# A change to a kernel

A Trainium2 kernel in raw Bass. Each change is traced through the code before it is run; then its result is given, and at the end why.

## The inputs

From the reference program:

~~~python
kernel_name = 'mk_flamingo_gated_d1_seqx_r4_f5b802'
~~~

The reference program's inputs, by name, type and shape:

~~~text
x: float32 [4, 512, 512]
ctx_512: float32 [4, 512, 128]
g_xattn: float32 [1]
g_ffn: float32 [1]
L0_xattn_Wq: float32 [128, 128]
L0_xattn_Wk: float32 [128, 128]
L0_xattn_gamma_raw: float32 []
L0_ffn_gate_w: float32 [8, 512]
L0_ffn_w1: float32 [8, 1024, 512]
L0_ffn_w2: float32 [8, 512, 1024]
L0_ffn_w3: float32 [8, 1024, 512]
~~~

## The kernel

This version passes the check below. Parts that the changes do not touch are left out, as marked.

~~~python
from contextlib import ExitStack
import concourse.bass as bass
from concourse import mybir
F32 = mybir.dt.float32
F32R = mybir.dt.float32r
BF16 = mybir.dt.bfloat16
I8 = mybir.dt.int8
I32 = mybir.dt.int32
U32 = mybir.dt.uint32
ALU = mybir.AluOpType
ACT = mybir.ActivationFunctionType
AX = mybir.AxisListType
P = 128
B, N, D = 4, 512, 512
TOKENS = B * N
TB = N // P
TILES = B * TB
HALF = TILES // 2
KTH = int(N * 0.3)
SIM_SCALE = 1.0 / (32.0 ** 0.5 * 4.0)
EPS = 1e-5
XBUFS = 3
SOON = 2
EARLY = 2
E, I = 8, 1024
DC = D // P
IC = I // P
COLS = 512
REGION = TOKENS + P
META = D
# ... lines 31 to 37 stand in the diff
BIG = 3.0e38
MOST_BLOCKS = 2 * TOKENS // P + E
def build(nc, x, ctxT, wq_rows, wk_rows, gateT, weights, gains, out):
    routed = nc.dram_tensor("routed", (E * REGION, ROW), F32).ap()
    x_tiles = x.rearrange("(b i p) d -> b p i d", p=P, i=TB)
    out_tiles = out[0:TOKENS, :].rearrange("(b i p) d -> b p i d", p=P, i=TB)
    w_groups = weights.rearrange("e p (q n) -> e q p n", q=GROUPS)
    stack = ExitStack()
    with stack:
        def sb(name, shape, dt=F32, on=stack):
            return on.enter_context(nc.sbuf_tensor(name, shape, dt))
        def sem(name):
            return stack.enter_context(nc.semaphore(name))
        raw = sb("raw", [P, GROUPS, OPS * OPW])
        w_hi = [sb(f"w{q}_hi", [P, OPS, OPW], F32R) for q in range(2)]
        w_lo = [sb(f"w{q}_lo", [P, OPS, OPW], F32R) for q in range(2)]
        ident = sb("ident", [P, P])
# ... lines 55 to 59 left out
        y_row = sb("y_row", [P, 1], I32)
        no_shift = sb("no_shift", [P, 1], I32)
        early_blocks = sb("early_blocks", [P, 1], I32)
# ... lines 63 to 75 stand in the diff
        gain_in = sb("gain_in", [P, 3], F32, part1)
# ... lines 77 to 83 stand in the diff
        rsqrt_pow = sb("rsqrt_pow", [P, TB], F32, part1)
        low = sb("low", [P, TILES, 2], F32, part1)
        high = sb("high", [P, TILES, 2], F32, part1)
        probe = [sb(f"probe{k}", [P, TILES, 2], F32, part1) for k in range(2)]
# ... lines 88 to 97 left out
        rank8 = sb("rank8", [P, TILES, 8], F32, part1)
        pick = sb("pick", [P, TILES, 8], F32, part1)
        thr = sb("thr", [P, TILES], F32, part1)
        settled = sb("settled", [P, 1], F32, part1)
# ... lines 102 to 108 stand in the diff
        ln_s = sb("ln_s", [P, B, TB], F32, part1)
        ln_o = sb("ln_o", [P, 2, B, TB], F32, part1)
        score = sb("score", [P, TB, E], F32, part1)
        best = sb("best", [P, TB, 8], F32, part1)
        best_at = sb("best_at", [P, TB, 8], U32, part1)
        best_f = sb("best_f", [P, TB, 2], F32, part1)
        lead = sb("lead", [P, TB, 2], F32, part1)
# ... lines 116 to 119 left out
        mask = sb("mask", [P, TB, E], BF16, part1)
        before = sb("before", [P, B + 1, E], BF16, part1)
# ... lines 122 to 141 left out
        h = sb("h", [P, 2, COLS])
        y = sb("y", [P, D])
# ... lines 144 to 150 stand in the diff
        IN_WORK = (4096 + TB * ROW + 2 * D) // N
        masked = [work[:, N * k:N * (k + 1)] for k in range(IN_WORK)]
        masked += [rows_own[:, :, :].rearrange("p i n -> p (i n)")[:, N * k:N * (k + 1)] for k in range(TILES - IN_WORK)]
        below = [raw[:, 2, TB * D + 128 * k:TB * D + 128 * (k + 1)].bitcast(I8) for k in range(TILES)]
# ... lines 155 to 167 stand in the diff
        settled_ps = bank[6][0:1, 64:65]
        wqk_in, gate_in, gain_in_s = sem("wqk_in"), sem("gate_in"), sem("gain_in_s")
        ctx_in = [sem(f"ctx_in{b}") for b in range(B)]
        x_in = [sem(f"x_in{k}") for k in range(XBUFS)]
        raw_in = [sem(f"raw_in{q}") for q in range(GROUPS)]
        raw_in_0 = [sem(f"raw_in_0_{q}") for q in range(GROUPS)]
        hi_in = [sem(f"hi_in{q}") for q in range(2)]
        consts = sem("consts")
        wqk_mm, wqk_set = sem("wqk_mm"), sem("wqk_set")
        qk_mm, qk_out, sim_mm, sim_out = sem("qk_mm"), sem("qk_out"), sem("sim_mm"), sem("sim_out")
        sim_moments, sd_set = sem("sim_moments"), sem("sd_set")
# ... lines 179 to 192 stand in the diff
        table_set, pool_step = sem("table_set"), sem("pool_step")
        hi_set = [sem(f"hi_set{q}") for q in range(GROUPS)]
        lo_set = [sem(f"lo_set{q}") for q in range(GROUPS)]
        xtile_free, y_out = sem("xtile_free"), sem("y_out")
        xtile_in, xT_mm, xhi_set, xT_set = sem("xtile_in"), sem("xT_mm"), sem("xhi_set"), sem("xT_set")
        gate_mm, piece_done = [sem("gate_mm0"), sem("gate_mm1")], [sem(f"piece_done{q}") for q in range(GROUPS)]
        silu_set, h_set = [sem("silu_set0"), sem("silu_set1")], [sem("h_set0"), sem("h_set1")]
        hT_mm, hhi_set = [sem("hT_mm0"), sem("hT_mm1")], [sem("hhi_set0"), sem("hhi_set1")]
        hT_set = [sem("hT_set0"), sem("hT_set1")]
        y_set, y_added = sem("y_set"), sem("y_added")
# ... lines 203 to 210 left out
        def _(sp):
            sp.dma_start(wq[:, :], wq_rows).then_inc(wqk_in, 16)
            sp.dma_start(wk[:, :], wk_rows).then_inc(wqk_in, 16)
            for b in range(B):
                sp.dma_start(ctx_sb[:, b, :], ctxT[:, b, :]).then_inc(ctx_in[b], 16)
# ... lines 216 to 223 stand in the diff
                sp.dma_start(out_tiles[b], xb[k][:, :, :]).then_inc(x1_stored[k], 16)
                if b + XBUFS < B:
                    sp.wait_ge(x1_stored[k], 16)
                    sp.wait_ge(rows_set, TB * (b + 1))
                    sp.dma_start(xb[k][:, :, :], x_tiles[b + XBUFS]).then_inc(x_in[k], 16)
# ... lines 229 to 232 left out
            def fill_up(e, done):
                at = entry(sp, 4, e, 0, E * REGION - P)
                sp.dma_start(routed[bass.ds(at, P), :], pad[:, :]).then_inc(done, 16)
# ... lines 236 to 266 left out
        def _(pool):
            nc.gpsimd.memset(half_pow[:, :], 0.5)
            nc.gpsimd.memset(rsqrt_pow[:, :], -0.5)
            nc.gpsimd.memset(ident[:, :], 0.0)
            nc.gpsimd.memset(no_shift[:, :], 0)
            nc.gpsimd.memset(upper[:, :], 1.0)
            nc.gpsimd.memset(ones_b[:, :], 1.0)
# ... lines 274 to 279 stand in the diff
            nc.gpsimd.iota(token_no[:, :], [[P, TILES]], 0, 1)
            pool.drain()
            nc.gpsimd.affine_select(out=ident[:, :], in_=ident[:, :], compare_op=ALU.not_equal, fill=1.0,
# ... lines 283 to 287 left out
            nc.gpsimd.memset(small[:, 0:1], 0.0).then_inc(consts, 1)
            pool.wait_ge(consts, 1)
            pool.dma_start(out[TOKENS:TOKENS + P, :], pad[:, 0:D]).then_inc(y_added, 16)
            for half in range(2):
# ... lines 292 to 315 stand in the diff
                    for k in range(2):
                        nc.gpsimd.indirect_dma_start(
                            routed, bass.IndirectOffsetOnAxis(ap=place_i[:, b, i, k:k + 1], axis=0),
                            rows[b][:, i, :], None, bounds_check=E * REGION - 1, oob_is_err=True,
# ... lines 320 to 345 stand in the diff
            pool.wait_ge(table_set, 1)
            pool.wait_ge(y_added, 16)
            for k in range(XBUFS):
                pool.wait_ge(x1_stored[k], 16 * len(range(k, B, XBUFS)))
# ... lines 350 to 358 left out
            with pool.Fori(0, E - 1) as e:
                for q in range(GROUPS):
                    pool.wait_ge(lo_set[q], OPS * e + OPS)
# ... lines 362 to 367 left out
        def _(pe):
            pe.wait_ge(wqk_in, 32)
            nc.tensor.matmul(bank[7][:, 0:P], wq[:, :], wk[:, :], start=True, stop=True).then_inc(wqk_mm, 1)
            def project(b):
                pe.wait_ge(ctx_in[b], 16)
                nc.tensor.matmul(bank[4 + b % 2][:, :], wqk[:, :], ctx_sb[:, b, :], start=True, stop=True).then_inc(qk_mm, 1)
# ... lines 374 to 376 left out
            for b in range(B):
                pe.wait_ge(qk_out, b + 1)
                for i in range(TB):
                    if b > 0:
                        pe.wait_ge(sim_out, TB * (b - 1) + i + 1)
# ... lines 382 to 440 stand in the diff
            def three(out_ap, hi, lo, hi_w, lo_w, start, stop):
                nc.tensor.matmul(out_ap, hi, hi_w, start=start, stop=False)
                nc.tensor.matmul(out_ap, lo, hi_w, start=False, stop=False)
                return nc.tensor.matmul(out_ap, hi, lo_w, start=False, stop=stop)
            def transpose_x(n):
                pe.wait_ge(xtile_in, n * 16)
                for c in range(DC):
                    last = nc.tensor.transpose(bank[X_BANK][:, c * P:(c + 1) * P], xtile[:, c * P:(c + 1) * P], ident[:, :])
                last.then_inc(xT_mm, 1)
            def first_layer(s, which, c):
                into = (GATE if which == 0 else UP)[s]
                cols = slice(which * COLS, (which + 1) * COLS)
                last = three(bank[into][:, :], xT_hi[:, c, :], xT_lo[:, c, :], w_hi[s][:, c, cols], w_lo[s][:, c, cols],
                             c == 0, c == DC - 1)
                if c == DC - 1 and which == 0:
                    last.then_inc(gate_mm[s], 1)
                return last
            def transpose_h(s):
                for c in range(DC):
                    last = nc.tensor.transpose(bank[H_BANK[s]][:, c * P:(c + 1) * P], h[:, s, c * P:(c + 1) * P], ident[:, :])
                last.then_inc(hT_mm[s], 1)
            def second_layer(chunks):
                for k in chunks:
                    s, cols = k // DC, slice(k % DC * P, (k % DC + 1) * P)
                    w_cols = slice(k % 2 * COLS, (k % 2 + 1) * COLS)
                    last = three(bank[Y_BANK][:, :], hT_hi[:, s, cols], hT_lo[:, s, cols], w_hi[2][:, k // 2, w_cols],
# ... lines 467 to 506 left out
        def _(act):
# ... lines 508 to 515 left out
            def projected(b):
# ... lines 517 to 519 left out
                nc.scalar.activation(QT[b % 2], bank[4 + b % 2][:, :], ACT.Copy).then_inc(qk_out, 1)
            def similar(b):
                for i in range(TB):
                    act.wait_ge(sim_mm, b * TB + i + 1)
                    nc.scalar.activation(S[:, b * TB + i, :], bank[i][:, :], ACT.Copy).then_inc(sim_out, 1)
            def count(half, k):
                act.wait_ge(probe_set[half], k + 1)
                for n in range(ON_VECTOR, HALF):
                    t = half * HALF + n
                    last = nc.scalar.activation(signs[half * (HALF - ON_VECTOR) + n - ON_VECTOR], S[:, t, :], ACT.Sign,
                                                bias=probe[k % 2][:, t, 0:1], scale=-1.0, accum_out=act_sum[:, t:t + 1])
                last.then_inc(act_counted[half], 1)
            projected(0)
            projected(1)
            similar(0)
            projected(2)
# ... lines 536 to 543 stand in the diff
                    count(0, k + 1)
            def count_masked(t):
                return nc.scalar.activation(below[t], masked[t], ACT.Sign, bias=small[:, 6:7], scale=1.0,
                                            accum_out=act_sum[:, t:t + 1])
# ... lines 548 to 604 stand in the diff
                act.wait_ge(xT_mm, n)
                nc.scalar.activation(xT_hi[:, :, :], bank[X_BANK][:, :].rearrange("p (c n) -> p c n", c=DC), ACT.Copy).then_inc(xhi_set, 1)
            def silu(s, nth):
                act.wait_ge(gate_mm[s], nth)
                nc.scalar.activation(act_g[:, s, :], bank[GATE[s]][:, :], ACT.Silu).then_inc(silu_set[s], 1)
            def h_high(s, nth):
                act.wait_ge(hT_mm[s], nth)
                nc.scalar.activation(hT_hi[:, s, :], bank[H_BANK[s]][:, :], ACT.Copy).then_inc(hhi_set[s], 1)
# ... lines 613 to 615 left out
            act.wait_ge(raw_in_0[2], 16)
# ... lines 617 to 621 left out
            with act.Fori(0, E) as e:
                change = entry(act, 2, e, 0, 1 << 20)
                arrived = act.snap(e * 16 + 16)
                with blocks(act, e) as g:
                    nth = act.snap(g + 1)
                    with act.If(g == change):
                        done = [act.snap(g * OPS + j + 1) for j in range(OPS)]
# ... lines 629 to 654 left out
        def _(dve):
            V = nc.vector
# ... lines 657 to 674 stand in the diff
                    V.bn_stats(sim_stats[:, b, i, :], S[:, TB * b + i, :])
            def sim_spread(half):
                dve.drain()
                for t in range(half * HALF, (half + 1) * HALF):
                    last = V.bn_aggr(sim_mv[:, t, :], sim_stats[:, t // TB, t % TB, :])
                last.then_inc(sim_moments, 1)
            V.memset(low[:, :, 1], 296.6)
            V.memset(high[:, :, 1], 58.9)
            def first_probes(half):
                ts = slice(half * HALF, (half + 1) * HALF)
                dve.wait_ge(sd_set, half + 1)
                V.scalar_tensor_tensor(probe[0][:, ts, 0], sim_sd[:, ts], 0.5, sim_mv[:, ts, 0], ALU.mult, ALU.add).then_inc(probe_set[half], 1)
# ... lines 687 to 692 stand in the diff
                    V.tensor_scalar(flags[n], S[:, t, :], probe[k % 2][:, t, 0:1], None, ALU.is_ge, ALU.add,
                                    accum_out=probe[k % 2][:, t, 1:2])
            def all_counts(half, k):
                dve.wait_ge(act_counted[half], k + 1)
# ... lines 697 to 709 left out
            def second_probes(half):
                ts = slice(half * HALF, (half + 1) * HALF)
                all_counts(half, 0)
                V.scalar_tensor_tensor(frac[:, :], probe[0][:, ts, 1], -AIM, slope[:, ts], ALU.add, ALU.mult)
                dve.drain()
                V.tensor_tensor(probe[1][:, ts, 0], probe[0][:, ts, 0], frac[:, :], ALU.add).then_inc(probe_set[half], 1)
                tighten(half, 0)
            def next_probes(half, k):
                ts = slice(half * HALF, (half + 1) * HALF)
                all_counts(half, k)
                tighten(half, k)
                V.tensor_tensor(span[:, :, :], low[:, ts, :], high[:, ts, :], ALU.subtract)
                dve.drain()
                V.reciprocal(inv[:, :], span[:, :, 1])
                dve.drain()
                V.scalar_tensor_tensor(frac[:, :], low[:, ts, 1], -AIM, inv[:, :], ALU.add, ALU.mult)
                dve.drain()
                V.scalar_tensor_tensor(frac[:, :], frac[:, :], 0.95, span[:, :, 0], ALU.min, ALU.mult)
# ... lines 728 to 752 stand in the diff
            V.tensor_tensor(c1, tanh_x, small[:, 1:2], ALU.subtract)
# ... lines 754 to 769 stand in the diff
            V.copy_predicated(last_probe[:, :, 0], in_window[:, :], high[:, :, 0])
            dve.drain()
            V.memset(small[:, 6:7], BIG / 4).then_inc(probe_final, 1)
            dve.drain()
            for pair in range(TILES // 4):
                tiles = range(pair * 4, pair * 4 + 4)
# ... lines 776 to 778 left out
                for t in tiles:
                    V.tensor_tensor(masked[t], masked[t], S[:, t, :], ALU.add).then_inc(masked_set, 1)
                dve.drain()
                for t in tiles:
                    V.max(top8[:, t, :], masked[t]).then_inc(top8_set, 1)
            dve.wait_ge(all_counted, 1)
# ... lines 785 to 813 left out
            V.memset(small[:, 3:4], 0.0).then_inc(thr_set, 1)
            dve.drain()
            def mask_A(b):
                dve.wait_ge(sig_set, b + 1)
                for i in range(TB):
                    t = b * TB + i
                    last = V.scalar_tensor_tensor(A[b % 2][:, i, :], S[:, t, :], thr[:, t:t + 1], A[b % 2][:, i, :],
                                                  ALU.is_ge, ALU.mult)
# ... lines 822 to 844 stand in the diff
                V.tensor_tensor(chosen[:, :, :, :], expert_no[:, :, :, :], best_f[:, :, :].unsqueeze(3).to_broadcast([P, TB, 2, E]), ALU.is_equal)
                dve.drain()
                V.tensor_tensor(mask[:, :, :], chosen[:, :, 0, :], chosen[:, :, 1, :], ALU.add)
                V.tensor_reduce(mask_sum[:, :], chosen[:, :, :, :].rearrange("p i k e -> p e (i k)"), AX.X, ALU.add)
                dve.drain()
                V.tensor_tensor(before[:, b + 1, :], before[:, b, :], mask_sum[:, :], ALU.add).then_inc(mask_set, 1)
# ... lines 851 to 886 left out
                    V.tensor_copy(table[0:1, :], table_f[0:1, :]).then_inc(table_set, 1)
                if b == SOON - 1:
# ... lines 889 to 911 stand in the diff
                V.tensor_copy(meta_next[:, :], xtile[:, META:META + E])
                V.tensor_copy(token_next[:, :], xtile[:, ROW - 1:ROW].bitcast(I32)).then_inc(xtile_free, 1)
                V.tensor_tensor(xT_lo[:, :, :], bank[X_BANK][:, :].rearrange("p (c n) -> p c n", c=DC), xT_hi[:, :, :].bitcast(F32),
                                ALU.subtract).then_inc(xT_set, 1)
# ... lines 916 to 920 left out
            def product(s, nth, ups):
                dve.wait_ge(silu_set[s], nth)
                dve.wait_ge(piece_done[s], ups)
                V.tensor_tensor(h[:, s, :], bank[UP[s]][:, :], act_g[:, s, :], ALU.mult).then_inc(h_set[s], 1)
# ... lines 925 to 989 left out
~~~

## The check

Each version is built for the chip and then run in the instruction-level simulator with its race detector on. The run must end, and the outputs must be finite and agree with the reference within bounds. A version can fail by a data race, a semaphore race, a deadlock, NaN or inf, wrong values, a read of memory that it has not written, or a refusal by the build. The simulator fills memory that was never written with NaN and refuses most reads of bytes that still belong to an earlier tile.

## Change 1, to the kernel above

~~~diff
--- before.py
+++ after.py
@@ -31,7 +31,7 @@
 ROW = D + E + 1
 GROUPS, OPS, OPW = 3, 4, 1024
 SEARCH = 4
-ON_VECTOR = 2
+ON_VECTOR = 3
 WINDOW = 8
 AIM = KTH - (WINDOW + 1) / 2
 NEWTON = 180.5
@@ -63,13 +63,19 @@
         table = sb("table", [1, 5 * E], I32)
         pad = sb("pad", [P, ROW])
         part1 = ExitStack()
-        S = sb("S", [P, TILES, N], F32, part1)
-        work = sb("work", [P, 4096 + TB * ROW + 2 * D], F32, part1)
+        front = sb("front", [P, TILES * N + 4096 + TB * ROW + 2 * D], F32, part1)
+        S = front[:, 0:TILES * N].rearrange("p (t n) -> p t n", n=N)
+        work = front[:, TILES * N:TILES * N + 4096 + TB * ROW + 2 * D]
         xb_own = sb("xb_own", [P, XBUFS - 1, TB, D], F32, part1)
         rows_own = sb("rows_own", [P, TB, ROW], F32, part1)
         wq = sb("wq", [P, P], F32, part1)
         wk = sb("wk", [P, P], F32, part1)
         gate_w = sb("gate_w", [P, DC, E], F32, part1)
+        gate_c = sb("gate_c", [P, DC, E], F32, part1)
+        row_sum = sb("row_sum", [P, TILES], F32, part1)
+        minus_mean = sb("minus_mean", [P, B, TB], F32, part1)
+        spread = sb("spread", [P, TILES], F32, part1)
+        gap = sb("gap", [P, TB], F32, part1)
         upper = sb("upper", [P, P], BF16, part1)
         ones_b = sb("ones_b", [P, P], BF16, part1)
         ones_f = sb("ones_f", [P, 1], F32, part1)
@@ -77,7 +83,6 @@
         gain = sb("gain", [P, 6], F32, part1)
         tanh_x, gamma, tanh_f, c1, c2, neg_c1 = (gain[:, k:k + 1] for k in range(6))
         small = sb("small", [P, 16], F32, part1)
-        sim_stats = sb("sim_stats", [P, B, TB, 6], F32, part1)
         sim_mv = sb("sim_mv", [P, TILES, 2], F32, part1)
         sim_sd = sb("sim_sd", [P, TILES], F32, part1)
         half_pow = sb("half_pow", [P, TILES], F32, part1)
@@ -102,7 +107,7 @@
         settled_i = sb("settled_i", [P, 1], I32, part1)
         max8 = sb("max8", [P, 8], F32, part1)
         ln_stats = sb("ln_stats", [P, TB, 6], F32, part1)
-        ln_mv = sb("ln_mv", [P, 2, B, TB, 2], F32, part1)
+        ln_mv = sb("ln_mv", [P, B, TB, 2], F32, part1)
         ln_v = sb("ln_v", [P, 2, B, TB], F32, part1)
         ln_r = sb("ln_r", [P, 2, B, TB], F32, part1)
         ln_m = sb("ln_m", [P, 2, B, TB], F32, part1)
@@ -144,7 +149,11 @@
         w_hi.append(sb("w2_hi", [P, OPS, OPW], F32R))
         w_lo.append(sb("w2_lo", [P, OPS, OPW], F32R))
         ctx_sb = work[:, 0:2048].rearrange("p (b n) -> p b n", b=B)
-        wqk = work[:, 4096 + TB * ROW:4096 + TB * ROW + P]
+        EARLY_AT = 4096 + TB * ROW
+        base_score = wk[:, :].rearrange("p (b i e) -> p b i e", b=B, e=E)
+        wqk = work[:, EARLY_AT:EARLY_AT + P]
+        ones = work[:, EARLY_AT + P:EARLY_AT + 2 * P]
+        sim_stats = work[:, EARLY_AT + 2 * P:EARLY_AT + 2 * P + 6 * TILES].rearrange("p (b i s) -> p b i s", b=B, s=6)
         QT = [work[:, 2048 + N * k:2048 + N * (k + 1)] for k in range(2)]
         flags = [work[:, 3072 + 256 * k:3328 + 256 * k].bitcast(BF16) for k in range(ON_VECTOR)]
         signs = [work[:, 3840 + 128 * k:3968 + 128 * k].bitcast(I8) for k in range(2 * (HALF - ON_VECTOR))]
@@ -155,13 +164,16 @@
         left_over = masked[TILES - 1]
         A = [work[:, 2048 * k:2048 * (k + 1)].rearrange("p (i n) -> p i n", i=TB) for k in range(2)]
         rows = [rows_own, work[:, 4096:4096 + TB * ROW].rearrange("p (i n) -> p i n", i=TB),
-                S[:, :, :].rearrange("p t n -> p (t n)")[:, TILES * N - TB * ROW:].rearrange("p (i n) -> p i n", i=TB), rows_own]
-        xfT = [work[:, 4096 + TB * ROW + D * k:4096 + TB * ROW + D * (k + 1)] for k in range(2)]
+                front[:, 3 * TB * N:3 * TB * N + TB * ROW].rearrange("p (i n) -> p i n", i=TB), rows_own]
+        even = [S[:, TB * k:TB * (k + 1), :] for k in (0, 1, 2, 1)]
+        xfT = [[raw[:, 1, D * k:D * (k + 1)] for k in range(2)]] * XBUFS + [[work[:, EARLY_AT + D * k:EARLY_AT + D * (k + 1)] for k in range(2)]]
         xb = [xb_own[:, k, :, :] for k in range(XBUFS - 1)] + [raw[:, 2, 0:TB * D].rearrange("p (i n) -> p i n", i=TB)]
         bank = [stack.enter_context(nc.psum_tensor(f"bank{k}", [P, COLS], F32)) for k in range(8)]
         GATE, UP, Y_BANK, X_BANK = (0, 2), (1, 3), 7, 6
         H_BANK = (4, 5)
-        scores_ps = bank[6][:, 0:TB * E].rearrange("p (i e) -> p i e", e=E)
+        scores_ps = bank[6][:, 128:128 + TILES * E].rearrange("p (b i e) -> p b i e", b=B, e=E)
+        base_ps = bank[7][:, 128:128 + TILES * E].rearrange("p (b i e) -> p b i e", b=B, e=E)
+        gate_ps = bank[7][:, 64:64 + E]
         rank_ps = bank[7][:, 0:TB * E].rearrange("p (i e) -> p i e", e=E)
         early_ps = bank[7][:, TB * E:TB * E + 1]
         total_ps = bank[0][:, 0:E]
@@ -179,14 +191,16 @@
         probe_set = [sem("probe_set0"), sem("probe_set1")]
         act_counted = [sem("act_counted0"), sem("act_counted1")]
         probe_final, masked_set = sem("probe_final"), sem("masked_set")
-        top8_set, all_counted = sem("top8_set"), sem("all_counted")
+        top8_set, half_counted, all_counted = sem("top8_set"), sem("half_counted"), sem("all_counted")
         settled_set, settled_mm, thr_set = sem("settled_set"), sem("settled_mm"), sem("thr_set")
         gains_act, gains_set = sem("gains_act"), sem("gains_set")
-        ln1_stats, ln2_stats, base_set = sem("ln1_stats"), sem("ln2_stats"), sem("base_set")
+        ln1_stats, base_set = sem("ln1_stats"), sem("base_set")
         ln1_set, ln2_set, pads_in = sem("ln1_set"), sem("ln2_set"), sem("pads_in")
         sig_set, A_set, AA_mm, x1_set = sem("sig_set"), sem("A_set"), sem("AA_mm"), sem("x1_set")
         x1_stored = [sem(f"x1_stored{k}") for k in range(XBUFS)]
         rows_set, xfT_mm, xfT_out, scores_mm = sem("rows_set"), sem("xfT_mm"), sem("xfT_out"), sem("scores_mm")
+        gate_sums, gate_set, base_mm, base_out, even_out = sem("gate_sums"), sem("gate_set"), sem("base_mm"), sem("base_out"), sem("even_out")
+        ones_set, mean_set, spread_set = sem("ones_set"), sem("mean_set"), sem("spread_set")
         lead_set, share_set, mask_set, rank_mm = sem("lead_set"), sem("share_set"), sem("mask_set"), sem("rank_mm")
         place_set, routed_in, total_mm = sem("place_set"), [sem(f"routed_in{b}") for b in range(B)], sem("total_mm")
         early_set, first_pads_in = sem("early_set"), sem("first_pads_in")
@@ -216,8 +230,9 @@
             for b in range(XBUFS):
                 sp.dma_start(xb[b][:, :, :], x_tiles[b]).then_inc(x_in[b], 16)
             sp.dma_start(gate_w[:, :, :], gateT).then_inc(gate_in, 16)
-            for q in range(2):
-                sp.dma_start(raw[:, q, :], w_groups[0, q]).then_inc(raw_in_0[q], 16)
+            sp.dma_start(raw[:, 0, :], w_groups[0, 0]).then_inc(raw_in_0[0], 16)
+            sp.wait_ge(base_mm, TB * XBUFS)
+            sp.dma_start(raw[:, 1, :], w_groups[0, 1]).then_inc(raw_in_0[1], 16)
             for b in range(B):
                 k = b % XBUFS
                 sp.wait_ge(x1_set, TB * (b + 1))
@@ -274,6 +289,7 @@
             nc.gpsimd.memset(ones_f[:, :], 1.0)
             nc.gpsimd.memset(pad[:, :], 0.0)
             nc.gpsimd.memset(before[:, 0, :], 0.0)
+            nc.gpsimd.memset(ones, 1.0).then_inc(ones_set, 1)
             nc.gpsimd.iota(rank8[:, :, :], [[0, TILES], [1, 8]], 1, 0, allow_small_or_imprecise_dtypes=True)
             nc.gpsimd.iota(expert_no[:, :, :, :], [[0, 2 * TB], [1, E]], 0, 0, allow_small_or_imprecise_dtypes=True)
             nc.gpsimd.iota(region_row[:, :, :], [[0, TB], [REGION, E]], 0, 0, allow_small_or_imprecise_dtypes=True)
@@ -292,24 +308,25 @@
                 ts = slice(half * HALF, (half + 1) * HALF)
                 pool.wait_ge(sim_moments, half + 1)
                 nc.gpsimd.tensor_tensor(sim_sd[:, ts], sim_mv[:, ts, 1], half_pow[:, ts], ALU.pow).then_inc(sd_set, 1)
-                if half == 0:
-                    pool.wait_ge(x_in[1], 16)
-                    for q in range(2):
-                        pool.dma_start(w_hi[q][:, :, :].rearrange("p j n -> p (j n)"), w_groups[0, q]).then_inc(hi_in[q], 16)
+            for q in range(2):
+                pool.dma_start(w_hi[q][:, :, :].rearrange("p j n -> p (j n)"), w_groups[0, q]).then_inc(hi_in[q], 16)
             steps = [0]
             def then(instruction):
                 steps[0] += 1
                 instruction.then_inc(pool_step, 1)
                 pool.wait_ge(pool_step, steps[0])
-            def scales(k, b, stats, done):
-                pool.wait_ge(stats, b + 1)
-                then(nc.gpsimd.tensor_scalar(ln_v[:, k, b, :], ln_mv[:, k, b, :, 1], EPS, 1.0, ALU.add, ALU.mult))
-                then(nc.gpsimd.tensor_tensor(ln_r[:, k, b, :], ln_v[:, k, b, :], rsqrt_pow[:, :], ALU.pow))
-                then(nc.gpsimd.tensor_tensor(ln_m[:, k, b, :], ln_r[:, k, b, :], ln_mv[:, k, b, :, 0], ALU.mult))
-                if k == 0:
-                    nc.gpsimd.tensor_scalar(ln_s[:, b, :], ln_r[:, k, b, :], c1, 1.0, ALU.mult, ALU.add)
-                nc.gpsimd.tensor_scalar(ln_o[:, k, b, :], ln_m[:, k, b, :], neg_c1 if k == 0 else -1.0, 1.0,
-                                        ALU.mult, ALU.mult).then_inc(done, 1)
+            def base_scales(b):
+                pool.wait_ge(ln1_stats, b + 1)
+                then(nc.gpsimd.tensor_scalar(ln_v[:, 0, b, :], ln_mv[:, b, :, 1], EPS, 1.0, ALU.add, ALU.mult))
+                then(nc.gpsimd.tensor_tensor(ln_r[:, 0, b, :], ln_v[:, 0, b, :], rsqrt_pow[:, :], ALU.pow))
+                then(nc.gpsimd.tensor_tensor(ln_m[:, 0, b, :], ln_r[:, 0, b, :], ln_mv[:, b, :, 0], ALU.mult))
+                nc.gpsimd.tensor_scalar(ln_s[:, b, :], ln_r[:, 0, b, :], c1, 1.0, ALU.mult, ALU.add)
+                nc.gpsimd.tensor_scalar(ln_o[:, 0, b, :], ln_m[:, 0, b, :], neg_c1, 1.0, ALU.mult, ALU.mult).then_inc(ln1_set, 1)
+            def row_scales(b):
+                pool.wait_ge(spread_set, b + 1)
+                then(nc.gpsimd.tensor_scalar(ln_v[:, 1, b, :], spread[:, TB * b:TB * (b + 1)], 1.0 / D, EPS, ALU.mult, ALU.add))
+                then(nc.gpsimd.tensor_tensor(ln_r[:, 1, b, :], ln_v[:, 1, b, :], rsqrt_pow[:, :], ALU.pow))
+                nc.gpsimd.tensor_tensor(ln_o[:, 1, b, :], ln_r[:, 1, b, :], minus_mean[:, b, :], ALU.mult).then_inc(ln2_set, 1)
             def route(b, tiles):
                 pool.wait_ge(place_set, b + 1)
                 for i in tiles:
@@ -320,26 +337,19 @@
                         ).then_inc(routed_in[b], 16)
             pool.wait_ge(gains_set, 1)
             for b in range(EARLY):
-                scales(0, b, ln1_stats, ln1_set)
+                base_scales(b)
                 pool.drain()
                 for i in range(TB):
                     nc.gpsimd.tensor_scalar(xb[b][:, i, :], xb[b][:, i, :], ln_s[:, b, i:i + 1],
                                             ln_o[:, 0, b, i:i + 1], ALU.mult, ALU.add).then_inc(base_set, 1)
-            for q in range(2):
-                pool.wait_ge(hi_in[q], 16)
-                pool.wait_ge(raw_in_0[q], 16)
-                for j in range(OPS):
-                    nc.gpsimd.tensor_tensor(w_lo[q][:, j, :], raw[:, q, j * OPW:(j + 1) * OPW], w_hi[q][:, j, :].bitcast(F32),
-                                            ALU.subtract).then_inc(lo_set[q], 1)
-            scales(0, 2, ln1_stats, ln1_set)
-            scales(1, 0, ln2_stats, ln2_set)
-            scales(1, 1, ln2_stats, ln2_set)
+            base_scales(2)
+            row_scales(0)
+            row_scales(1)
             route(0, range(TB))
-            scales(0, 3, ln1_stats, ln1_set)
-            scales(1, 2, ln2_stats, ln2_set)
-            route(1, range(TB // 2))
-            scales(1, 3, ln2_stats, ln2_set)
-            route(1, range(TB // 2, TB))
+            base_scales(3)
+            row_scales(2)
+            route(1, range(TB))
+            row_scales(3)
             route(2, range(TB))
             route(3, range(TB))
             pool.wait_ge(xT_set, 2)
@@ -382,59 +392,75 @@
                     nc.tensor.matmul(bank[i][:, :], QT[b % 2][:, i * P:(i + 1) * P], ctx_sb[:, b, :], start=True, stop=True).then_inc(sim_mm, 1)
                 if b + 2 < B:
                     project(b + 2)
+            pe.wait_ge(gate_in, 16)
+            pe.wait_ge(ones_set, 1)
+            for c in range(DC):
+                last = nc.tensor.matmul(gate_ps, ones, gate_w[:, c, :], start=(c == 0), stop=(c == DC - 1))
+            last.then_inc(gate_sums, 1)
+            def base_scores(b):
+                def transpose_tile(i):
+                    pe.wait_ge(base_set, TB * b + i + 1)
+                    if TB * b + i >= 2:
+                        pe.wait_ge(xfT_out, TB * b + i - 1)
+                    for c in range(DC):
+                        last = nc.tensor.transpose(bank[4 + i % 2][:, c * P:(c + 1) * P], xb[b % XBUFS][:, i, c * P:(c + 1) * P], ident[:, :])
+                    last.then_inc(xfT_mm, 1)
+                transpose_tile(0)
+                for i in range(TB):
+                    if i + 1 < TB:
+                        transpose_tile(i + 1)
+                    pe.wait_ge(xfT_out, TB * b + i + 1)
+                    for c in range(DC):
+                        last = nc.tensor.matmul(base_ps[:, b, i, :], xfT[b][i % 2][:, c * P:(c + 1) * P], gate_c[:, c, :],
+                                                start=(c == 0), stop=(c == DC - 1))
+                    last.then_inc(base_mm, 1)
+            pe.wait_ge(consts, 1)
+            pe.wait_ge(gate_set, 1)
+            for b in range(XBUFS):
+                base_scores(b)
             pe.wait_ge(settled_set, 1)
-            pe.wait_ge(consts, 1)
             nc.tensor.matmul(settled_ps, ones_f[:, :], settled[:, :], start=True, stop=True).then_inc(settled_mm, 1)
-            def add_transposed(b, tiles):
+            def add_transposed(b):
                 At = A[b % 2]
                 pe.wait_ge(A_set, b + 1)
-                for i in tiles:
+                for i in range(TB):
                     if b > 0:
                         pe.wait_ge(x1_set, TB * (b - 1) + i + 1)
+                        pe.wait_ge(even_out, TB * (b - 1) + i + 1)
                     nc.tensor.matmul(bank[i][:, :], ident[:, :], At[:, i, :], start=True, stop=False)
                     for j in range(TB):
                         last = nc.tensor.matmul(bank[i][:, j * P:(j + 1) * P], At[:, j, i * P:(i + 1) * P],
                                                 ident[:, :], start=False, stop=(j == TB - 1))
                     last.then_inc(AA_mm, 1)
-            def scores(b):
-                if b == 0:
-                    pe.wait_ge(gate_in, 16)
-                def transpose_tile(i):
-                    pe.wait_ge(rows_set, TB * b + i + 1)
-                    if TB * b + i >= 2:
-                        pe.wait_ge(xfT_out, TB * b + i - 1)
+            def even_scores(b):
+                pe.wait_ge(even_out, TB * (b + 1))
+                for i in range(TB):
                     for c in range(DC):
-                        last = nc.tensor.transpose(bank[4 + i % 2][:, c * P:(c + 1) * P], rows[b][:, i, c * P:(c + 1) * P], ident[:, :])
-                    last.then_inc(xfT_mm, 1)
-                transpose_tile(0)
-                for i in range(TB):
-                    if i + 1 < TB:
-                        transpose_tile(i + 1)
-                    pe.wait_ge(xfT_out, TB * b + i + 1)
-                    for c in range(DC):
-                        last = nc.tensor.matmul(scores_ps[:, i, :], xfT[i % 2][:, c * P:(c + 1) * P], gate_w[:, c, :],
+                        last = nc.tensor.matmul(scores_ps[:, b, i, :], even[b][:, c, i * P:(i + 1) * P], gate_c[:, c, :],
                                                 start=(c == 0), stop=(c == DC - 1))
-                    last.then_inc(scores_mm, 1)
+                last.then_inc(scores_mm, 1)
             def ranks(b):
                 pe.wait_ge(mask_set, b + 1)
-                for i in range(TB):
-                    nc.tensor.matmul(rank_ps[:, i, :], upper[:, :], mask[:, i, :], start=True, stop=False)
-                    for j in range(i):
-                        nc.tensor.matmul(rank_ps[:, i, :], ones_b[:, :], mask[:, j, :], start=False, stop=False)
-                    last = nc.tensor.matmul(rank_ps[:, i, :], ones_b[:, :], before[:, b, :], start=False, stop=True)
+                nc.tensor.matmul(rank_ps, upper[:, :], mask[:, :, :], start=True, stop=False)
+                for j in range(TB - 1):
+                    nc.tensor.matmul(rank_ps[:, j + 1:, :], ones_b[:, :], mask[:, j:j + 1, :].to_broadcast([P, TB - 1 - j, E]),
+                                     start=False, stop=False)
+                last = nc.tensor.matmul(rank_ps, ones_b[:, :], before[:, b:b + 1, :].to_broadcast([P, TB, E]), start=False, stop=True)
                 if b == SOON - 1:
                     last = nc.tensor.matmul(early_ps, ones_b[:, :], before[:, b + 1, 0:1], start=True, stop=True)
                 last.then_inc(rank_mm, 1)
-            add_transposed(0, range(TB))
-            add_transposed(1, range(TB))
-            scores(0)
-            for b in range(1, B):
-                if b + 1 < B:
-                    add_transposed(b + 1, range(TB // 2))
-                ranks(b - 1)
-                if b + 1 < B:
-                    add_transposed(b + 1, range(TB // 2, TB))
-                scores(b)
+            add_transposed(0)
+            add_transposed(1)
+            even_scores(0)
+            add_transposed(2)
+            even_scores(1)
+            ranks(0)
+            add_transposed(3)
+            ranks(1)
+            even_scores(2)
+            base_scores(3)
+            even_scores(3)
+            ranks(2)
             pe.wait_ge(mask_set, B)
             nc.tensor.matmul(total_ps, ones_b[:, :], before[:, B, :], start=True, stop=True).then_inc(total_mm, 1)
             ranks(B - 1)
@@ -536,8 +562,8 @@
             similar(1)
             projected(3)
             similar(2)
+            similar(3)
             count(0, 0)
-            similar(3)
             for k in range(SEARCH):
                 count(1, k)
                 if k + 1 < SEARCH:
@@ -548,57 +574,84 @@
             def split_high(q, steps):
                 for j in steps:
                     nc.scalar.activation(w_hi[q][:, j, :], raw[:, q, j * OPW:(j + 1) * OPW], ACT.Copy).then_inc(hi_set[q], 1)
-            act.wait_ge(probe_final, 1)
-            for t in range(TILES):
-                act.wait_ge(masked_set, t + 1)
-                last = count_masked(t)
-            last.then_inc(all_counted, 1)
+            def xfT_copies(b):
+                for i in range(TB):
+                    act.wait_ge(xfT_mm, TB * b + i + 1)
+                    if TB * b + i >= 2:
+                        act.wait_ge(base_mm, TB * b + i - 1)
+                    nc.scalar.activation(xfT[b][i % 2], bank[4 + i % 2][:, :], ACT.Copy).then_inc(xfT_out, 1)
+                act.wait_ge(base_mm, TB * (b + 1))
+                nc.scalar.activation(base_score[:, b, :, :], base_ps[:, b, :, :], ACT.Copy).then_inc(base_out, 1)
+            def late_base(b):
+                act.wait_ge(ln1_set, b + 1)
+                for i in range(TB):
+                    nc.scalar.activation(xb[b % XBUFS][:, i, :], xb[b % XBUFS][:, i, :], ACT.Identity,
+                                         bias=ln_o[:, 0, b, i:i + 1], scale=ln_s[:, b, i:i + 1]).then_inc(base_set, 1)
             def sigmoids(b):
                 if b >= 2:
                     act.wait_ge(AA_mm, TB * (b - 1))
                 act.wait_ge(top8_set, TILES // 2)
-                act.wait_ge(all_counted, 1)
                 nc.scalar.activation(A[b % 2], S[:, b * TB:(b + 1) * TB, :], ACT.Sigmoid, scale=SIM_SCALE).then_inc(sig_set, 1)
-            def xfT_copies(b):
-                for i in range(TB):
-                    act.wait_ge(xfT_mm, TB * b + i + 1)
-                    if TB * b + i >= 2:
-                        act.wait_ge(scores_mm, TB * b + i - 1)
-                    nc.scalar.activation(xfT[i % 2], bank[4 + i % 2][:, :], ACT.Copy).then_inc(xfT_out, 1)
-            def normal_rows(b):
-                act.wait_ge(ln2_set, b + 1)
-                if b < 2:
-                    act.wait_ge(thr_set, 1)
+            def even_rows(b):
+                if b == 3:
+                    act.wait_ge(scores_mm, 2)
+                for i in range(TB):
+                    act.wait_ge(AA_mm, TB * b + i + 1)
+                    nc.scalar.activation(even[b][:, i, :], bank[i][:, :], ACT.Copy, scale=c2).then_inc(even_out, 1)
+            def spreads(b):
+                act.wait_ge(mean_set, b + 1)
                 if b == 2:
                     act.wait_ge(A_set, B)
                 if b == 3:
                     act.wait_ge(routed_in[0], 16 * 2 * TB)
                 for i in range(TB):
+                    t = TB * b + i
+                    last = nc.scalar.activation(rows[b][:, i, 0:D], xb[b % XBUFS][:, i, :], ACT.Square, bias=minus_mean[:, b, i:i + 1],
+                                                scale=1.0, accum_out=spread[:, t:t + 1])
+                last.then_inc(spread_set, 1)
+            def normal_rows(b):
+                act.wait_ge(ln2_set, b + 1)
+                for i in range(TB):
                     nc.scalar.activation(rows[b][:, i, 0:D], xb[b % XBUFS][:, i, :], ACT.Identity, bias=ln_o[:, 1, b, i:i + 1],
                                          scale=ln_r[:, 1, b, i:i + 1]).then_inc(rows_set, 1)
-            def late_base(b):
-                act.wait_ge(ln1_set, b + 1)
-                for i in range(TB):
-                    nc.scalar.activation(xb[b % XBUFS][:, i, :], xb[b % XBUFS][:, i, :], ACT.Identity,
-                                         bias=ln_o[:, 0, b, i:i + 1], scale=ln_s[:, b, i:i + 1]).then_inc(base_set, 1)
             def shares(b):
                 act.wait_ge(lead_set, b + 1)
                 nc.scalar.activation(share[:, :, :], lead[:, :, :], ACT.Sigmoid).then_inc(share_set, 1)
-            sigmoids(0)
-            sigmoids(1)
+            xfT_copies(0)
+            xfT_copies(1)
+            late_base(2)
+            xfT_copies(2)
+            act.wait_ge(probe_final, 1)
+            for t in range(TILES):
+                if t == 3 * TB:
+                    act.wait_ge(half_counted, 1)
+                    sigmoids(0)
+                    sigmoids(1)
+                act.wait_ge(masked_set, t + 1)
+                last = count_masked(t)
+                if t == TILES // 2 - 1:
+                    last.then_inc(half_counted, 1)
+            last.then_inc(all_counted, 1)
+            even_rows(0)
             sigmoids(2)
+            spreads(0)
+            even_rows(1)
             normal_rows(0)
-            xfT_copies(0)
-            for b in range(1, B):
-                if b + 2 < B:
-                    sigmoids(b + 2)
-                shares(b - 1)
-                normal_rows(b)
-                xfT_copies(b)
-                if b == 1:
-                    late_base(2)
-                    late_base(3)
-            shares(B - 1)
+            sigmoids(3)
+            spreads(1)
+            shares(0)
+            even_rows(2)
+            normal_rows(1)
+            late_base(3)
+            xfT_copies(3)
+            spreads(2)
+            shares(1)
+            even_rows(3)
+            normal_rows(2)
+            spreads(3)
+            shares(2)
+            normal_rows(3)
+            shares(3)
             nc.scalar.preload_act_table(ACT.Silu)
             act.wait_ge(total_mm, 1)
             def x_high(n):
@@ -657,18 +710,16 @@
             def row_moments(b, tiles):
                 for i in tiles:
                     V.bn_stats(ln_stats[:, i, :], xb[b % XBUFS][:, i, :])
-            def aggregate(k, b, done):
-                dve.drain()
-                for i in range(TB):
-                    last = V.bn_aggr(ln_mv[:, k, b, i, :], ln_stats[:, i, :])
-                last.then_inc(done, 1)
-                dve.drain()
-            def stats(k, b, done):
-                row_moments(b, range(TB))
-                aggregate(k, b, done)
+            def aggregate(b):
+                dve.drain()
+                for i in range(TB):
+                    last = V.bn_aggr(ln_mv[:, b, i, :], ln_stats[:, i, :])
+                last.then_inc(ln1_stats, 1)
+                dve.drain()
             def x_stats(b):
                 dve.wait_ge(x_in[b % XBUFS], 16 * (b // XBUFS + 1))
-                stats(0, b, ln1_stats)
+                row_moments(b, range(TB))
+                aggregate(b)
             def sim_rows(b):
                 for i in range(TB):
                     dve.wait_ge(sim_out, TB * b + i + 1)
@@ -687,6 +738,7 @@
                 V.scalar_tensor_tensor(low[:, ts, 0], sim_sd[:, ts], -0.2, sim_mv[:, ts, 0], ALU.mult, ALU.add)
                 V.scalar_tensor_tensor(high[:, ts, 0], sim_sd[:, ts], 1.2, sim_mv[:, ts, 0], ALU.mult, ALU.add)
                 V.tensor_scalar(slope[:, ts], sim_sd[:, ts], 1.0 / NEWTON, None, ALU.mult)
+                dve.drain()
             def flag(half, k):
                 for n in range(ON_VECTOR):
                     t = half * HALF + n
@@ -728,25 +780,6 @@
                 dve.drain()
                 V.tensor_tensor(probe[(k + 1) % 2][:, ts, 0], low[:, ts, 0], frac[:, :], ALU.subtract).then_inc(probe_set[half], 1)
                 dve.drain()
-            sim_rows(0)
-            sim_rows(1)
-            sim_spread(0)
-            dve.wait_ge(x_in[0], 16)
-            row_moments(0, range(2))
-            first_probes(0)
-            row_moments(0, range(2, TB))
-            aggregate(0, 0, ln1_stats)
-            flag(0, 0)
-            sim_rows(2)
-            second_probes(0)
-            sim_rows(3)
-            sim_spread(1)
-            dve.wait_ge(x_in[1], 16)
-            row_moments(1, range(2))
-            first_probes(1)
-            row_moments(1, range(2, TB))
-            aggregate(0, 1, ln1_stats)
-            flag(1, 0)
             dve.wait_ge(gains_act, 1)
             V.tensor_tensor(small[:, 1:2], tanh_x, gamma, ALU.mult)
             dve.drain()
@@ -754,16 +787,34 @@
             V.tensor_scalar(c2, small[:, 1:2], 0.5, None, ALU.mult)
             dve.drain()
             V.tensor_scalar(neg_c1, c1, -1.0, None, ALU.mult).then_inc(gains_set, 1)
+            sim_rows(0)
+            sim_rows(1)
+            sim_spread(0)
+            dve.wait_ge(x_in[0], 16)
+            row_moments(0, range(2))
+            first_probes(0)
+            sim_rows(2)
+            flag(0, 0)
+            sim_rows(3)
+            sim_spread(1)
+            row_moments(0, range(2, TB))
+            aggregate(0)
+            first_probes(1)
+            second_probes(0)
+            dve.wait_ge(x_in[1], 16)
+            flag(1, 0)
             second_probes(1)
-            flag(0, 1)
-            next_probes(0, 1)
-            flag(1, 1)
-            next_probes(1, 1)
-            x_stats(2)
-            for k in range(2, SEARCH):
+            x_stats(1)
+            for k in range(1, SEARCH):
                 for half in range(2):
                     flag(half, k)
                     next_probes(half, k)
+                    if k == 1 and half == 0:
+                        x_stats(2)
+                    if k == 1 and half == 1:
+                        dve.wait_ge(gate_sums, 1)
+                        V.scalar_tensor_tensor(gate_c[:, :, :], gate_ps.unsqueeze(1).to_broadcast([P, DC, E]), -1.0 / D,
+                                               gate_w[:, :, :], ALU.mult, ALU.add).then_inc(gate_set, 1)
             V.tensor_scalar(in_window[:, :], high[:, :, 1], float(KTH - WINDOW), None, ALU.is_ge)
             dve.drain()
             last_probe = probe[SEARCH % 2]
@@ -822,23 +873,39 @@
                 last.then_inc(A_set, 1)
             def x1(b):
                 for i in range(TB):
-                    dve.wait_ge(AA_mm, TB * b + i + 1)
-                    dve.wait_ge(base_set, TB * b + i + 1)
+                    t = TB * b + i
+                    dve.wait_ge(AA_mm, t + 1)
+                    dve.wait_ge(xfT_mm, t + 1)
                     V.scalar_tensor_tensor(xb[b % XBUFS][:, i, :], bank[i][:, :], c2, xb[b % XBUFS][:, i, :],
-                                           ALU.mult, ALU.add).then_inc(x1_set, 1)
-                dve.drain()
-                stats(1, b, ln2_stats)
+                                           ALU.mult, ALU.add, accum_out=row_sum[:, t:t + 1]).then_inc(x1_set, 1)
+                dve.drain()
+                V.tensor_scalar(minus_mean[:, b, :], row_sum[:, TB * b:TB * (b + 1)], -1.0 / D, None, ALU.mult).then_inc(mean_set, 1)
+            def split_low(q, done, steps):
+                for j in steps:
+                    dve.wait_ge(hi_set[q], done * OPS + j + 1)
+                    V.tensor_tensor(w_lo[q][:, j, :], raw[:, q, j * OPW:(j + 1) * OPW], w_hi[q][:, j, :].bitcast(F32),
+                                    ALU.subtract).then_inc(lo_set[q], 1)
+            def first_low(q, steps):
+                dve.wait_ge(hi_in[q], 16)
+                dve.wait_ge(raw_in_0[q], 16)
+                for j in steps:
+                    V.tensor_tensor(w_lo[q][:, j, :], raw[:, q, j * OPW:(j + 1) * OPW], w_hi[q][:, j, :].bitcast(F32),
+                                    ALU.subtract).then_inc(lo_set[q], 1)
             def choose(b):
-                dve.wait_ge(scores_mm, TB * (b + 1))
-                V.tensor_copy(score[:, :, :], scores_ps)
+                dve.wait_ge(scores_mm, b + 1)
+                dve.wait_ge(base_out, b + 1)
+                V.tensor_tensor(score[:, :, :], scores_ps[:, b, :, :], base_score[:, b, :, :], ALU.add)
                 dve.drain()
                 for i in range(TB):
                     V.max(best[:, i, :], score[:, i, :])
                 dve.drain()
                 for i in range(TB):
                     V.max_index(best_at[:, i, :], best[:, i, :], score[:, i, :])
-                V.tensor_tensor(lead[:, :, 0], best[:, :, 0], best[:, :, 1], ALU.subtract)
-                V.tensor_tensor(lead[:, :, 1], best[:, :, 1], best[:, :, 0], ALU.subtract).then_inc(lead_set, 1)
+                V.tensor_tensor(gap[:, :], best[:, :, 0], best[:, :, 1], ALU.subtract)
+                dve.drain()
+                dve.wait_ge(ln2_set, b + 1)
+                V.tensor_tensor(lead[:, :, 0], gap[:, :], ln_r[:, 1, b, :], ALU.mult)
+                V.scalar_tensor_tensor(lead[:, :, 1], gap[:, :], -1.0, ln_r[:, 1, b, :], ALU.mult, ALU.mult).then_inc(lead_set, 1)
                 dve.drain()
                 V.tensor_copy(best_f[:, :, :], best_at[:, :, 0:2])
                 dve.drain()
@@ -889,23 +956,23 @@
                     V.tensor_copy(early_i[:, :], early_ps)
                     dve.drain()
                     V.tensor_single_scalar(early_blocks[:, :], early_i[:, :], 7, ALU.logical_shift_right).then_inc(early_set, 1)
-            def split_low(q, done, steps):
-                for j in steps:
-                    dve.wait_ge(hi_set[q], done * OPS + j + 1)
-                    V.tensor_tensor(w_lo[q][:, j, :], raw[:, q, j * OPW:(j + 1) * OPW], w_hi[q][:, j, :].bitcast(F32),
-                                    ALU.subtract).then_inc(lo_set[q], 1)
             mask_A(0)
             mask_A(1)
+            first_low(0, range(2))
             x1(0)
             mask_A(2)
             x1(1)
+            first_low(0, range(2, OPS))
             choose(0)
+            mask_A(3)
+            x1(2)
             x_stats(3)
-            mask_A(3)
-            for b in range(2, B):
-                x1(b)
-                choose(b - 1)
-            choose(B - 1)
+            choose(1)
+            x1(3)
+            choose(2)
+            first_low(1, range(2))
+            choose(3)
+            first_low(1, range(2, OPS))
             V.memset(small[:, 5:6], 0.0).then_inc(y_out, 1)
             def x_low(n):
                 dve.wait_ge(xhi_set, n)
~~~

### Trace

1. Hunks in order.
- `ON_VECTOR` goes from 2 to 3.
- `S` and `work` become slices of `front`. `gate_c`, `row_sum`, `minus_mean`, `spread` and `gap` are new. `sim_stats` moves into `work`, and `ln_mv` loses a dimension.
- `base_score` lies in `wk`, `ones` in `work`. `rows[2]`, `even` and `xfT` get new places.
- `scores_ps` takes bank 6 [128:256], `base_ps` bank 7 [128:256], `gate_ps` bank 7 [64:72].
- Semaphores are added and `ln2_stats` goes.
- SP delays group 1 of `raw` until `base_mm` 12.
- Pool loses the low split and gains `row_scales`.
- PE gets gate sums, `base_scores`, `even_scores` and wide `ranks`.
- Act gets `even_rows`, `spreads` and early sigmoids.
- DVE has a new order, `accum_out` in `x1`, `first_low` and a scaled `choose`.

2. Space. The new part1 buffers add 32+16+16+16+4 = 84 floats; `sim_stats` (96) and half of `ln_mv` (32) go. The net is 44 floats less.

3. Offsets in `work` (7204 floats). Flags cover 3072..3840 and ten signs cover 3840..5120. `EARLY_AT` = 6180, `wqk` 6180..6308, `ones` 6308..6436, `sim_stats` 6436..6532. `masked[12]` covers 6144..6656. Does it overwrite `ones` too early? DVE passes `dve.wait_ge(gate_sums, 1)` before any masked tile, and `sim_stats` is read only by DVE before that. Pool writes `ones` before `ones_set`, on which PE waits.

4. `rows[2]` = front[6144:8228], which is S tiles 12..15 plus `work[0:36]`, the start of `A[0]`. Act writes it in `spreads(2)`, after `even_rows(2)` waited for `AA_mm` 12 (PE is done with A(2)) and after `A_set` 4 (DVE is done with S[12:16]). This overlap is ordered.

5. `even`: batch 0 writes S[0:4] after `AA_mm` 1..4, which follows `mask_A(0)`. Batch 3 reuses S[4:8] after `scores_mm` 2, so PE has read `even[1]`. The bank contents are A + Aᵀ, which is symmetric, so `even[b][:, c, i*P:(i+1)*P]` serves as the transposed operand. Batch 2 uses S[8:12], away from `rows[2]`.

6. Early sigmoids overwrite `masked[0..7]`. Act's own counts 0..7 are closed by `half_counted` and DVE's maxima by `top8_set` 8. The later masked tiles start at float 4096, while `A` ends there. Lines 785 to 813 are left out; the former kernel already wrote `A` while DVE could be in them.

7. `xfT` for batches 0 to 2 is `raw[:, 1, 0:1024]`. The weight load of that group waits for `base_mm` 12, when all its reads are done. Batch 3 uses work 6180..7204, long after the masked maxima. Buffer reuse is held by `base_mm >= TB*b+i-1`: tile 2 waits for 1, tile 15 for 14.

8. `x1` overwrites `xb` in place. PE's transpose of the same tile is covered by `dve.wait_ge(xfT_mm, t + 1)`, and base completion follows because the transpose waited on `base_set`. The reload of `xb[0]` waits for `rows_set` 4, after Act's `Square` and normalising reads, and for the store.

9. Can two producers confuse `base_set`? Pool gives 1..8. Act's first increment comes after `xfT_copies(1)`, which needs `xfT_mm` 8 and so `base_set` 8. Counts 9..16 are Act's alone. `lo_set` for the first pieces now comes only from DVE, followed by its own later splits.

10. Deadlock trace. `settled_mm` now follows twelve base tiles, which need `gate_set` (DVE, k = 1), `ln1_set` 3 and Act's copies; none need `thr_set`. `choose(0)` needs `scores_mm` 1, `ln2_set` 1, `ranks(0)` and `shares(0)`. PE reaches `ranks(0)` after `even_scores(1)`, which needs `even_out` 8; Act reaches `shares(0)` after `spreads(1)`, fed by the earlier `x1(1)`. Middle: `base_scores(3)` follows `ranks(1)`, which needs only `mask_set` 2, and that is signalled by `choose(1)` before its share is needed. Pool reaches `base_scales(3)` after `route(0)`, and `x_stats(3)` precedes `choose(1)`. Last: `ln2_set` 4 follows `route(1)`, already placed by `choose(1)`. The chain ends. `gains_act` is waited on earlier; its Act producer stands in left-out lines ahead of `projected(0)` or inside `projected`, and nothing printed ties it to DVE.

11. Arithmetic. `gate_c` is the gate minus its mean over D, so x1·`gate_c` is the centred score. Its positive per-row scale does not change the order, and `lead` multiplies the gap by `ln_r`. The row output is r·x − r·mean, with variance `spread`/D + EPS. `base_score` holds 16·8 = 128 floats, exactly `wk`, whose only read precedes. The wide `ranks` add tile j to tiles j+1..3 and `before` to all four, equal to the old sum; all columns of `rank_ps` are started by the first matmul.

12. PSUM by bytes. `gate_ps` is read before `gate_set`, which PE awaits before `base_ps` is written. Banks 0..3 are read by both Act (`even_rows`) and DVE (`x1`); the rewrite waits for both `x1_set` and `even_out`. Each batch has its own columns in `scores_ps` and `base_ps`. No byte is written beside an unordered reader.

13. PSUM by bank. Is every cross-engine pair on one bank ordered? `even_rows` and `x1` both start on `AA_mm` and read the same bank with no order. `even_scores(1)` can write bank 6 while `choose(0)` reads other columns. If the read of `rank_ps`, in left-out lines, comes before `choose(1)` waits for its share, `base_scores(3)` can write bank 7 beside it. The Trainium skill's PSUM page says that on hardware such pairs collide per bank and quadrant, reads against reads included. This stays open. Two reads of one tensor are not a race by bytes, and the two write cases touch disjoint columns. The `choose(0)` read also sits behind six DVE subtractions of 1024 floats, so an overlap in time is possible rather than certain.

14. Between batches 0 to 2, Act's copy of `base_ps` for one batch precedes `xfT_out` of the next batch on Act's strict FIFO, and PE's next bank 7 matmul waits for that increment. That pair is ordered.

15. Weighing. Slots, counts and arithmetic close, with no cycle and no unwritten read. The riskiest new access is the pair of readers on banks 0..3 together with the disjoint-column sharing of banks 6 and 7. By bytes it is closed by `pe.wait_ge(even_out, ...)` beside `x1_set`, and by the per-batch columns. By whole banks it is open and would show as a data race. The forecast is a narrow pass, with a bank conflict as the main alternative.

Verdict before the run: it passes the check (chance of passing: 58 in 100).

### Result

The version failed with a data race.

~~~text
PsumBankConflict: PSUM bank conflict (core 0): DVE READ(bank0) and the earlier Activation READ(bank0) both use PSUM bank 0, partitions 0-31, and nothing orders them: the earlier instruction is Activation instruction #103 and engine DVE is only synchronized with Activation instructions through #102.
Prior Instruction I-1325 : ACT Activation wait:S[AA_mm]>=1 out=[dt.float32@front_set:[[15396, 128], [1, 512]]] in=[dt.float32@bank0_set:[[512, 128], [1, 512]], 0, dt.float32@gain_set+4:[[6, 128], [1, 1]], 0] func=ActivationFunctionType.Copy  update:S[even_out]++1
Current Instruction I-1987 : DVE TensorScalarPtr wait:S[xfT_mm]>=1 out=[dt.float32@xb_own_set:[[4096, 128], [1, 512]], dt.float32@row_sum_set:[[16, 128], [1, 1]]] in=[dt.float32@bank0_set:[[512, 128], [1, 512]], dt.float32@gain_set+4:[[6, 128], [1, 1]], dt.float32@xb_own_set:[[4096, 128], [1, 512]]] op0=AluOpType.mult reverse0=False op1=AluOpType.add reverse1=False apply_transpose=False is_tensor_scalar_addr=False is_scalar_tensor_tensor=True is_tensor_tensor_scan=False negate_second_output=False  update:S[x1_set]++1
~~~

## Trying a fix

Step 13 found this: DVE's `x1` and Activation instruction #103 in `even_rows` read bank 0 unordered. `even_out` should gate `x1`. Its twins need care: `lead_set` can gate `even_scores`, and `base_ps` can leave bank 7, where waiting for `choose(1)` risks a cycle through `shares(1)`.

~~~diff
--- before.py
+++ after.py
@@ -173,5 +173,5 @@
         H_BANK = (4, 5)
         scores_ps = bank[6][:, 128:128 + TILES * E].rearrange("p (b i e) -> p b i e", b=B, e=E)
-        base_ps = bank[7][:, 128:128 + TILES * E].rearrange("p (b i e) -> p b i e", b=B, e=E)
+        base_ps = bank[6][:, 256:256 + TILES * E].rearrange("p (b i e) -> p b i e", b=B, e=E)
         gate_ps = bank[7][:, 64:64 + E]
         rank_ps = bank[7][:, 0:TB * E].rearrange("p (i e) -> p i e", e=E)
@@ -435,4 +435,6 @@
             def even_scores(b):
                 pe.wait_ge(even_out, TB * (b + 1))
+                if b > 0:
+                    pe.wait_ge(lead_set, b)
                 for i in range(TB):
                     for c in range(DC):
@@ -875,5 +877,5 @@
                 for i in range(TB):
                     t = TB * b + i
-                    dve.wait_ge(AA_mm, t + 1)
+                    dve.wait_ge(even_out, t + 1)
                     dve.wait_ge(xfT_mm, t + 1)
                     V.scalar_tensor_tensor(xb[b % XBUFS][:, i, :], bank[i][:, :], c2, xb[b % XBUFS][:, i, :],
~~~

`even_out` carries `AA_mm` and ends Act's read before `x1`. `lead_set` follows each score read. Batch 3's base copy precedes `even_rows(3)`, hence `x1(3)` and `choose(2)`, so bank 6 can hold `base_ps`. The new waits close no cycle in the printed order. `settled_set` likely follows `all_counted`, keeping the settled matmul behind batch 2's copy. That left-out placement, and any fault still hidden, are the main risks. Chance of passing: 77 in 100.

The patched version passed the check.

The pass confirms that the patch orders the bank 0 pair and its like. It was not run on a chip, and no run tested the `lead_set` wait or the move of `base_ps` alone. The placement of `settled_set` stayed a guess at left-out lines. The patch cures the fault and gives up the overlap of the two readers. `add_transposed` could now drop its `even_out` wait, since `x1_set` implies it.

## Why change 1 failed

The deciding rule is on the Trainium skill's PSUM page and is what the check enforces: accesses to a bank need order between engines by bank and 32-partition quadrant, reads included. One producer's count releases both readers without ordering them. Before the change, `x1` alone read the `add_transposed` results from banks 0 to 3, and its `x1_set` held off PE's rewrite.

A run on a chip could go wrong when the reads overlap in time: the page reports `PSUM_COLLISION`, status 1004 and mostly wrong data for colliding readers.

The trace in hindsight. Step 13 found the exact pair and cited the bank rule, then set it aside with "Two reads of one tensor are not a race by bytes". The check counts a PSUM bank conflict as a data race, so bytes were the wrong measure. The wait on `AA_mm` printed in both `x1` and `even_rows` settled it before the run. Step 12 holds by bytes, but it closes only the rewrite of the banks and not reader against reader. Step 15 names the data race that the open banks would show, yet forecasts a pass: `pe.wait_ge(even_out, ...)` and `x1_set` order PE's rewrite, not the two reads.

Step 13 also miscounts. With `OPS` = 4, `first_low(0, range(2, OPS))` puts two subtractions directly before `choose(0)`, not six; only four precede it in all.

Its further suspicion of bank 6 is likely real by the same rule, but no run showed it, since the first stopped at bank 0. It missed one more likely pair of the kind: `even_scores(3)` writing bank 6 beside the read in `choose(2)`. The read of `rank_ps` stands in left-out lines, so the bank 7 suspicion rests on its coming before `choose(1)` waits for its share. The patched version orders or separates them all.

To carry over. When a change adds a second engine that reads or writes a PSUM bank, look for a wait, or a chain of waits, that orders its accesses against the other engine's, by bank and quadrant. A shared wait on the PE producer orders both readers after PE, but not against each other.
